# Edge-sort placement in the first part, and moving the slot-table transposes into the node QKV pipeline of the third block

A Trainium2 kernel in raw Bass, reviewed for correctness before it was run.

## The reference

~~~python
import numpy as np
import jax
import jax.numpy as jnp
def _softmax(x, axis=-1):
    return jax.nn.softmax(x, axis=axis)
def _gelu(x):
    return jax.nn.gelu(x, approximate=True)
def _silu(x):
    return jax.nn.silu(x)
def _sigmoid(x):
    return jax.nn.sigmoid(x)
def _layernorm(x, axis=-1, eps=1e-05):
    m = jnp.mean(x, axis=axis, keepdims=True)
    v = jnp.var(x, axis=axis, keepdims=True)
    return (x - m) / jnp.sqrt(v + eps)
def _scatter_add(tgt, idx, src, axis=0):
    return tgt.at[idx].add(src)
def _segment_sum(src, seg, n):
    return jax.ops.segment_sum(src, seg, n)
kernel_name = 'mk_gnn_preln_d2_gnn_r8_8c6726'
def setup_inputs(seed: int=0):
    np.random.seed(seed)
    _w = jnp.asarray
    def _rec_inputs():
        import jax
        import jax.numpy as jnp
        _gk = jax.random.key(seed)
        x = -0.0008691 + 1 * jax.random.normal(jax.random.fold_in(_gk, 1), (6250, 128), jnp.float32)
        _s = jax.random.randint(jax.random.fold_in(_gk, 2), (50000,), 0, 6250, jnp.int32)
        _d = jax.random.randint(jax.random.fold_in(_gk, 3), (50000,), 0, 6250, jnp.int32)
        _loop = jnp.arange(6250, dtype=jnp.int32)
        src = jnp.concatenate([_s, _d, _loop])
        dst = jnp.concatenate([_d, _s, _loop])
        _o = jnp.argsort(dst, stable=True)
        src = src[_o]
        dst = dst[_o]
        return (x, src, dst)
    x, src, dst = _rec_inputs()
    def _L0_gnn_setup():
        import jax, jax.numpy as jnp
        import numpy as np
        N_NODES = 1250
        N_EDGES = 80000
        IN_DIM = 128
        OUT_DIM = 128
        key = jax.random.key(seed)
        k1, k2, k3 = jax.random.split(key, 3)
        x = jax.random.normal(k1, (N_NODES, IN_DIM), dtype=jnp.float32)
        edge_index = jax.random.randint(k2, (2, N_EDGES), 0, N_NODES, dtype=jnp.int64)
        W = jax.random.normal(k3, (IN_DIM, OUT_DIM), dtype=jnp.float32) * (1.0 / np.sqrt(IN_DIM))
        b = jnp.zeros((OUT_DIM,), dtype=jnp.float32)
        return {'x': x, 'edge_index': edge_index, 'W': W, 'b': b}
    _L0_gnn_all = _L0_gnn_setup()
    _L0_gnn_in = {k: v for k, v in _L0_gnn_all.items() if k in ('W', 'b')}
    del _L0_gnn_all
    def _L1_gnn_setup():
        import jax, jax.numpy as jnp
        import numpy as np
        D_MODEL = 128
        N_HEADS = 8
        HEAD_DIM = D_MODEL // N_HEADS
        N_NODES = 6250
        N_EDGES = 80000
        key = jax.random.key(seed)
        ks = jax.random.split(key, 10)
        sd = 1.0 / np.sqrt(D_MODEL)
        return {'node_embeds': jax.random.normal(ks[0], (N_NODES, D_MODEL), dtype=jnp.float32), 'edge_index': jax.random.randint(ks[1], (2, N_EDGES), 0, N_NODES, dtype=jnp.int64), 'Wq': jax.random.uniform(ks[2], (D_MODEL, D_MODEL), jnp.float32, -sd, sd), 'bq': jax.random.uniform(ks[3], (D_MODEL,), jnp.float32, -sd, sd), 'Wk': jax.random.uniform(ks[4], (D_MODEL, D_MODEL), jnp.float32, -sd, sd), 'bk': jax.random.uniform(ks[5], (D_MODEL,), jnp.float32, -sd, sd), 'Wv': jax.random.uniform(ks[6], (D_MODEL, D_MODEL), jnp.float32, -sd, sd), 'bv': jax.random.uniform(ks[7], (D_MODEL,), jnp.float32, -sd, sd), 'gamma': jnp.ones((D_MODEL,), jnp.float32), 'beta': jnp.zeros((D_MODEL,), jnp.float32)}
    _L1_gnn_all = _L1_gnn_setup()
    _L1_gnn_in = {k: v for k, v in _L1_gnn_all.items() if k in ('Wq', 'bq', 'Wk', 'bk', 'Wv', 'bv', 'gamma', 'beta')}
    del _L1_gnn_all
    return {'x': x, 'src': src, 'dst': dst, 'L0_gnn_W': _L0_gnn_in['W'], 'L0_gnn_b': _L0_gnn_in['b'], 'L1_gnn_Wq': _L1_gnn_in['Wq'], 'L1_gnn_bq': _L1_gnn_in['bq'], 'L1_gnn_Wk': _L1_gnn_in['Wk'], 'L1_gnn_bk': _L1_gnn_in['bk'], 'L1_gnn_Wv': _L1_gnn_in['Wv'], 'L1_gnn_bv': _L1_gnn_in['bv'], 'L1_gnn_gamma': _L1_gnn_in['gamma'], 'L1_gnn_beta': _L1_gnn_in['beta']}
def reference(x, src, dst, L0_gnn_W, L0_gnn_b, L1_gnn_Wq, L1_gnn_bq, L1_gnn_Wk, L1_gnn_bk, L1_gnn_Wv, L1_gnn_bv, L1_gnn_gamma, L1_gnn_beta):
    import jax
    import jax.numpy as jnp
    def _L0_gnn_ref(x, edge_index, W, b):
        import jax, jax.numpy as jnp
        import numpy as np
        N_NODES = 1250
        N_EDGES = 80000
        IN_DIM = 128
        OUT_DIM = 128
        n = x.shape[0]
        loop = jnp.arange(n, dtype=edge_index.dtype)
        src = jnp.concatenate([edge_index[0], loop])
        dst = jnp.concatenate([edge_index[1], loop])
        xw = x @ W
        ones = jnp.ones(dst.shape, dtype=x.dtype)
        deg = jax.ops.segment_sum(ones, dst, num_segments=n)
        dinv = jnp.where(deg > 0, jax.lax.rsqrt(deg), 0.0)
        norm = dinv[src] * dinv[dst]
        msg = xw[src] * norm[:, None]
        out = jax.ops.segment_sum(msg, dst, num_segments=n) + b
        return jax.nn.relu(out)
    def _L1_gnn_ref(node_embeds, edge_index, Wq, bq, Wk, bk, Wv, bv, gamma, beta):
        import jax, jax.numpy as jnp
        import numpy as np
        D_MODEL = 128
        N_HEADS = 8
        HEAD_DIM = D_MODEL // N_HEADS
        N_NODES = 6250
        N_EDGES = 80000
        num_nodes = node_embeds.shape[0]
        rows, cols = (edge_index[0], edge_index[1])
        src = node_embeds[rows]
        tgt = node_embeds[cols]
        q = (src @ Wq.T + bq).reshape(-1, N_HEADS, HEAD_DIM)
        k = (tgt @ Wk.T + bk).reshape(-1, N_HEADS, HEAD_DIM)
        v = (tgt @ Wv.T + bv).reshape(-1, N_HEADS, HEAD_DIM)
        att = jnp.einsum('ehd,ehd->eh', q, k) / jnp.sqrt(jnp.float32(HEAD_DIM))
        exp_att = jnp.exp(jnp.clip(att, -10.0, 10.0))
        att_sum = jax.ops.segment_sum(exp_att, rows, num_segments=num_nodes)
        att_norm = exp_att / (att_sum[rows] + 1e-08)
        weighted_v = (att_norm[..., None] * v).reshape(-1, D_MODEL)
        out = jax.ops.segment_sum(weighted_v, rows, num_segments=num_nodes)
        out = out + node_embeds
        mu = jnp.mean(out, axis=-1, keepdims=True)
        var = jnp.mean(jnp.square(out - mu), axis=-1, keepdims=True)
        out = (out - mu) * jax.lax.rsqrt(var + 1e-06) * gamma + beta
        return out
    edge_index = jnp.stack([src, dst])
    h = jnp.maximum(_layernorm(x, axis=-1), 0.0)
    x = x + _L0_gnn_ref(h, edge_index, L0_gnn_W, L0_gnn_b)
    h = jnp.maximum(_layernorm(x, axis=-1), 0.0)
    x = x + _L1_gnn_ref(h, edge_index, L1_gnn_Wq, L1_gnn_bq, L1_gnn_Wk, L1_gnn_bk, L1_gnn_Wv, L1_gnn_bv, L1_gnn_gamma, L1_gnn_beta)
    return x
_drawn_inputs = setup_inputs
def setup_inputs(seed=0):
    import zlib
    import numpy as np
    out = dict(_drawn_inputs(seed))
    spreads = {'L0_gnn_b': (0.0, 0.1), 'L1_gnn_gamma': (1.0, 0.2), 'L1_gnn_beta': (0.0, 0.1)}
    factors = {'L1_gnn_Wq': 5.994, 'L1_gnn_bq': 8.0, 'L1_gnn_Wk': 5.966, 'L1_gnn_bk': 8.0}
    for name, (base, spread) in spreads.items():
        noise = np.random.default_rng([zlib.crc32(name.encode()), seed]).standard_normal(out[name].shape)
        drawn = base * np.exp(spread * noise) if base else spread * noise
        out[name] = jnp.asarray(drawn.astype(out[name].dtype))
    for name, factor in factors.items():
        out[name] = (out[name] * factor).astype(out[name].dtype)
    return out
~~~

## The kernel before

This version passed the check below.

Parts that the change does not touch are left out, as marked.

~~~python
import concourse.bass as bass
from concourse import mybir
from contextlib import ExitStack
F32, F16, BF16 = mybir.dt.float32, mybir.dt.float16, mybir.dt.bfloat16
I32, U16 = mybir.dt.int32, mybir.dt.uint16
ALU = mybir.AluOpType
ACT = mybir.ActivationFunctionType
AX = mybir.AxisListType
ds = bass.ds
P = 128
D = 128
HEADS, HD = 8, 16
NODES, EDGES = 6250, 106250
NB = -(-NODES // P)
QUAD = 4
NODE_QUADS = -(-NB // QUAD)
LAST_QUAD = NB - (NODE_QUADS - 1) * QUAD
HALF_QUADS = NODE_QUADS // 2
NT = NODE_QUADS * QUAD
SPAN = 8
GROUPS = 4
BODY = SPAN * GROUPS
BODIES = -(-EDGES // (P * BODY))
ET = BODIES * BODY
EG = BODIES * GROUPS
LAST_TILE, LAST_FILL = EDGES // P, EDGES % P
HALF, HALVES = P // 2, 2 * NB
BATCH, SLOTS = 16, 2
ROUNDS = ET // (BATCH * SLOTS)
EARLY = 21
Y_ENDS = [6, 17, 32, NT]
Y_PARTS = len(Y_ENDS)
RANK_BODIES, RANKS = 5, 2 * -(-NB // 10)
RANK_START = 5
SORT_BODIES = BODIES - RANK_BODIES
SORTS = -(-ET // (SORT_BODIES * GROUPS))
V2S = SORTS - 1
SORT_T = SORTS * GROUPS * SORT_BODIES
PART_BODIES = [SORT_BODIES - SORT_BODIES // 2, SORT_BODIES // 2]
LAST_SORTS = [max(1, min(SORTS, LAST_TILE + 1 - (SORT_T - (GROUPS - k) * SORTS))) for k in range(GROUPS)]
CUT = PART_BODIES[0] * GROUPS * SORTS
PARTS, TILES = [slice(0, CUT), slice(CUT, SORT_T)], [CUT, SORT_T - CUT]
WIDTH = [-(-n // 8) * 8 for n in (NB + CUT, NB + (LAST_TILE + 1 - CUT) + NB)]
QUADS = 4
GROUP = QUAD * QUADS
FETCHED = GROUP - QUAD
PASSES = -(-sum(WIDTH) // FETCHED)
ST = -(-(PASSES + 1) * FETCHED // P) * P
FT = -(-(PASSES + 1) * QUAD // P) * P
WINDOWS = 3
META = 8
ROW = 2 * P + META
MSG = D + HEADS
NOWHERE = 131072.0
LIN = 16
MID = 255
EPS_H, EPS_OUT, EPS_SUM = 1e-5, 1e-6, 1e-8
def build(nc, x_in, src_in, dst_in, src_by_lane_in, dst_by_lane_in, dst_rows_in, w0_in, b0_in, wqkv_in, bqkv_in, gamma_in, beta_in,
          y_tab, kv_tab, tile_tab, src_tab, low_tab, out):
    ctx = ExitStack()
    def sb(name, shape, dt=F32):
        return ctx.enter_context(nc.sbuf_tensor(name, shape, dt))
    def sem(name):
        return ctx.enter_context(nc.semaphore(name))
# ... lines 65 to 73 left out
    with ctx:
# ... lines 75 to 121 left out
        with ExitStack() as c1, nc.Block() as block:
            def sb1(name, shape, dt=F32):
                return c1.enter_context(nc.sbuf_tensor(name, shape, dt))
            def ps1(name, shape):
                return c1.enter_context(nc.psum_tensor(name, shape, F32))
# ... lines 127 to 260 left out
            def _(v):
# ... lines 262 to 282 left out
                nc.vector.tensor_scalar(bad[:, :], lane[:, :], float(LAST_FILL), 2048.0, ALU.is_ge, ALU.mult)
                nc.vector.tensor_scalar(ident[:, :], iota[:, 0:P], lane[:, :], None, ALU.is_equal).then_inc(const_ready, 1)
                v.wait_ge(const_ready, 1)
                v.wait_ge(in_dst, 16)
# ... lines 287 to 298 left out
                then(nc.vector.tensor_scalar(tmp_i[:, :], src_l, 7, None, ALU.arith_shift_right))
                nc.vector.tensor_copy(sbk[:, :], tmp_i[:, :]).then_inc(buckets_ready, 1)
                def round(i):
                    for n in range(SLOTS):
# ... lines 303 to 321 left out
                nc.vector.scalar_tensor_tensor(out=nbias[:, :], in0=mean[:, :], scalar=-1.0, in1=rstd[:, :],
                                               op0=ALU.mult, op1=ALU.mult).then_inc(norm_ready, 1)
                with v.Fori(NODE_QUADS + 1, ROUNDS) as i:
                    round(i)
# ... lines 326 to 330 left out
                then(nc.vector.tensor_tensor(fewer[:, :, :], below[:, :, 1:NB + 2], below[:, :, 0:NB + 1], ALU.subtract))
                nc.vector.tensor_tensor(count[:, :, :], fewer[:, :, 1:NB + 1], fewer[:, :, 0:NB], ALU.subtract).then_inc(count_ready, 1)
                v.wait_ge(sdeg_done, 1)
                then(nc.vector.reciprocal(dinv[:, :], deg[:, :]))
                v.wait_ge(h_done, NODE_QUADS)
                for n in range(Y_PARTS):
                    part = y_part(n)
# ... lines 338 to 364 left out
                then(nc.vector.tensor_copy(low, tiles_i[:, 1, :]))
                then(nc.vector.scalar_tensor_tensor(out=tiles_i[:, 1, :], in0=total[:, 1, :], scalar=-1.0, in1=low,
                                                    op0=ALU.add, op1=ALU.add))
                then(nc.vector.tensor_scalar(tiles_i[:, 1, :], tiles_i[:, 1, :], float(P - 1), None, ALU.max))
                then(nc.vector.tensor_scalar(tiles_i[:, :, :], tiles_i[:, :, :], 7, None, ALU.arith_shift_right))
                then(nc.vector.tensor_copy(tiles[:, :, :], tiles_i[:, :, :]))
                then(nc.vector.tensor_tensor_scan(flat(tend), flat(tiles), zeros_h[:, 0:2 * NB], 0.0, ALU.add, ALU.add))
                then(nc.vector.tensor_tensor(tiles[:, :, :], tend[:, :, :], tiles[:, :, :], ALU.subtract))
                then(nc.vector.tensor_scalar(tiles[:, 1, :], tiles[:, 1, :], tend[:, 0, NB - 1:NB], None, ALU.subtract))
                then(nc.vector.tensor_tensor(tiles[:, :, :], tiles[:, :, :], iota[:, 0:NB].unsqueeze(1).to_broadcast([P, 2, NB]), ALU.add))
                nc.vector.tensor_scalar(count[:, 0, :], low, -1.0, float(P - 1), ALU.mult, ALU.add)
                then(nc.vector.tensor_scalar(count[:, 1, :], low, -1.0, None, ALU.add))
                then(nc.vector.tensor_scalar(tiles[:, :, :], tiles[:, :, :], float(2 ** LIN + P), -float(MID * 2 ** LIN), ALU.mult, ALU.add))
                then(nc.vector.tensor_tensor(tiles[:, :, :], tiles[:, :, :], count[:, :, :], ALU.add))
                then(nc.vector.memset(first[:, :, :], 0.0))
                then(nc.vector.tensor_tensor(first[:, :, 0:NB], tiles[:, :, :], before, ALU.add))
                then(nc.vector.memset(pos, 0.0))
                v.wait_ge(in_rest, 16 * 3)
                then(nc.vector.tensor_scalar(tmp_i[:, :], src_l, P - 1, None, ALU.bitwise_and))
# ... lines 384 to 392 left out
                def more_hots(i, k, b, more):
                    nc.vector.tensor_scalar(more_rel[:, :], dst_c[:, ds(i * BODY + k * SPAN, SPAN)], base[:, ds(b, 1)], None,
                                            ALU.subtract).then_inc(more_rel_set, 1)
                    wait_positive(v, more_rel_set, more + b + 1)
                    one_hots(more_hot[:, :, :], more_rel[:, :]).then_inc(more_ready, 1)
# ... lines 398 to 408 left out
                def relative(i, k, b):
                    nc.vector.tensor_scalar(rel[:, k, :], dst_c[:, ds(i * BODY + k * SPAN, SPAN)], base[:, ds(b, 1)], None,
                                            ALU.subtract).then_inc(rel_set, 1)
                def edges(i, beside):
                    lows, highs, mores = tables(i)
                    for k in range(GROUPS):
# ... lines 415 to 418 left out
                        with v.If(hi > lo):
# ... lines 420 to 428 left out
                            more_hots(i, k, hi, more)
                        v.wait_ge(sum_done[(k - 2) % GROUPS], i + (1 if k < 2 else 2))
                        v.wait_ge(rel_set, i * GROUPS + k + 1)
                        one_hots(hot[:, k % 2, :, :], rel[:, k, :]).then_inc(hot_ready[k], 1)
                        beside(k, 0)
                        v.wait_ge(hot_ready[k], i + 2)
                        v.wait_ge(acc_done[(k - 2) % GROUPS], i + 1)
                        v.wait_ge(sum_done[before], i + (1 if k == 0 else 2))
                        add_first(lows[k], before)
                        if k < GROUPS - 1:
# ... lines 439 to 461 left out
                    edges(i, rank)
                v.wait_ge(rank_step, RANK_START + 4 * RANK_BODIES * RANKS)
                v.wait_ge(bucket_hot, RANK_BODIES * RANKS + 3)
                then(nc.vector.tensor_copy(tmp_i[:, :], pos))
                lane_of, first_of = run.bitcast(I32), first_f.bitcast(I32)
                then(nc.vector.tensor_scalar(lane_of, tmp_i[:, :], P - 1, None, ALU.bitwise_and))
                nc.vector.tensor_scalar(run[:, PARTS[0]], lane_of[:, PARTS[0]], -1.0, float(P - 1), ALU.mult, ALU.add)
                nc.vector.tensor_copy(run[:, PARTS[1]], lane_of[:, PARTS[1]])
                then(nc.vector.tensor_scalar(first_of, tmp_i[:, :], LIN, None, ALU.arith_shift_right))
                then(nc.vector.tensor_copy(first_f, first_of))
                then(nc.vector.tensor_scalar(tmp_i[:, :], tmp_i[:, :], 7, 2 ** (LIN - 7) - 1, ALU.arith_shift_right, ALU.bitwise_and))
                then(nc.vector.tensor_copy(tile_f, tmp_i[:, :]))
                then(nc.vector.scalar_tensor_tensor(out=first_f, in0=tile_f, scalar=-float(MID), in1=first_f, op0=ALU.add, op1=ALU.is_equal))
                then(nc.vector.scalar_tensor_tensor(out=pos, in0=tile_f, scalar=float(NB - 1), in1=sbk[:, :], op0=ALU.add, op1=ALU.subtract))
                then(nc.vector.tensor_tensor(tile_f, sbk[:, :], pos, ALU.subtract))
                then(nc.vector.tensor_tensor(tile_f, tile_f, first_f, ALU.mult))
                then(nc.vector.tensor_tensor(pos, pos, tile_f, ALU.add))
                then(nc.vector.tensor_scalar(tile_f, sbk[:, :], float(NB), NOWHERE, ALU.is_ge, ALU.mult))
                then(nc.vector.tensor_tensor(pos, pos, tile_f, ALU.add))
                def take_sorted(part, own, to):
                    v.wait_ge(part_done, part + 1)
                    w = WIDTH[part]
# ... lines 484 to 493 left out
                for part in range(2):
                    def sort_body(n, sorts):
                        def move(k, half):
                            if k == 0 and half == 0:
# ... lines 498 to 502 left out
                                v.wait_ge(cols_staged, n * 2 + 2)
                            v.wait_ge(moved[(k - 2) % GROUPS], n + (1 if k < 2 else 2))
                            last = None
                            for m in (range(sorts[k] // 2), range(sorts[k] // 2, sorts[k]))[half]:
# ... lines 507 to 568 left out
            def _(act):
                def sum_below(begin, end):
                    with act.Fori(begin, end) as i:
                        for n, unused in enumerate((tmp_f, away)):
# ... lines 573 to 584 left out
                nc.scalar.activation(rstd[:, :], rstd[:, :], ACT.Sqrt).then_inc(std_done, 1)
                act.wait_ge(norm_ready, 1)
                with act.Fori(0, NODE_QUADS) as n:
                    for k in range(QUAD):
# ... lines 589 to 595 left out
                for n in range(Y_PARTS):
                    part = y_part(n)
                    act.wait_ge(y_ready, n + 1)
                    nc.scalar.activation(acc[:, part, 0:D], h[:, part, :], ACT.Copy).then_inc(acc_set, 1)
                def set_idx(i, k):
                    nc.scalar.activation(idx[:, k, :], src_c[:, ds(i * BODY + k * SPAN, SPAN)], ACT.Copy).then_inc(idx_set[k], 1)
                def set_next(i, k):
                    act.wait_ge(rows_in[k], (i + 1) * (16 * SPAN))
# ... lines 604 to 607 left out
                def of_bucket(b, slot):
                    act.wait_ge(bucket_hot, b + 1)
                    nc.scalar.activation(off, sbk[:, :], ACT.Abs, bias=iota[:, ds(b, 1)], scale=-1.0).then_inc(off_ready, 1)
                    act.wait_ge(off_ready, b + 1)
                    act.wait_ge(rank_step, b * 4 + (RANK_START - 4))
                    nc.scalar.activation(ohb[slot][:, :], off, ACT.Relu, bias=1.0, scale=-1.0).then_inc(bucket_hot, 1)
                act.sem_inc(bucket_hot, 1)
                for n in range(2):
# ... lines 616 to 623 left out
                def values(n, sorts):
                    act.wait_ge(cols_staged, n * 2 + 2)
                    for k in range(GROUPS):
                        act.wait_ge(v1_ready[(k - 2) % GROUPS], n + (1 if k < 2 else 2))
                        for m in range(sorts[k]):
                            last = nc.scalar.activation(sort_t[:, k % 2, m, :], iota_h[:, 0:P], ACT.Abs,
                                                        bias=minus[:, LO, k * SORTS + m:k * SORTS + m + 1])
                        last.then_inc(t_ready, 1)
                        act.wait_ge(t_ready, n * GROUPS + k + 1)
                        act.wait_ge(moved[(k - 2) % GROUPS], n + (1 if k < 2 else 2))
                        for m in range(sorts[k]):
                            c = k * SORTS + m
# ... lines 636 to 644 left out
            def _(pe):
# ... lines 646 to 651 left out
                pe.wait_ge(const_ready, 1)
                nc.tensor.matmul(ps_sum[1][:, 0:D], zeros_h[:, 0:P], zeros_h[:, 0:D], start=True, stop=True).then_inc(sum_done[GROUPS - 1], 1)
                nc.tensor.matmul(ps_deg[0:HALF, 0:HALVES], zeros_h[:, 0:HALF], zeros_h[:, 0:HALVES], start=True, stop=False)
                with pe.Fori(0, ROUNDS) as i:
                    for n in range(SLOTS):
# ... lines 657 to 659 left out
                        last.then_inc(hot_used, 1)
                nc.tensor.matmul(ps_deg[0:HALF, 0:HALVES], zeros_h[:, 0:HALF], zeros_h[:, 0:HALVES], start=False, stop=True).then_inc(deg_done, 1)
                pe.wait_ge(deg_ready, 1)
                for n in range(2):
# ... lines 664 to 672 left out
                nc.tensor.matmul(ps_cnt[:, 0:2 * NB], ones[:, :], edges_of, start=True, stop=True)
                nc.tensor.matmul(ps_cnt[:, 2 * NB:4 * NB], lower[:, :], edges_of, start=True, stop=True).then_inc(count_done, 1)
                def sums(ps, k, hots, done):
                    for n in range(SPAN):
# ... lines 677 to 730 left out
        with ExitStack() as c3, nc.Block() as block:
            def sb3(name, shape, dt=F32):
                return c3.enter_context(nc.sbuf_tensor(name, shape, dt))
            def ps3(name, shape):
                return c3.enter_context(nc.psum_tensor(name, shape, F32))
            by_slot = sb3("by_slot", [P, (ST + FT) // P, ROW])
            flat_slots = by_slot[:, :, :].rearrange("p g c -> p (g c)")
            halves = dst_t[:, :].bitcast(F16)
            src_h = halves[:, 0:ST + FT].rearrange("p (g c) -> p g c", c=P)
            low_h = halves[:, ST + FT:ST + 2 * FT].rearrange("p (g c) -> p g c", c=P)
            in_quads = lambda t: t.rearrange("p (s k d) -> p s k d", s=2, k=QUAD)
            a, aT = in_quads(flat_slots[:, 0:2 * QUAD * D]), in_quads(flat_slots[:, 2 * QUAD * D:4 * QUAD * D])
            h2 = in_quads(src_t[:, 0:2 * QUAD * D])
            hT = sb3("hT", [D, 2, QUAD, P])
            TG = ST // P
            tabs = by_tile[0:1, :].bitcast(I32)
            fetched_tab, filled_tab, window_tab = tabs[:, 0:ST], tabs[:, ST:ST + FT], tabs[:, ST + FT:ST + 2 * FT]
            rows_of_tiles = by_tile[:, :].rearrange("p (g c) -> p g c", c=ROW)
            filled_dst = hT[:, :, :, :].rearrange("p s k d -> p (s k) d")
            LOW, HIGH, TIDX, NARROW, RANK, BEFORE, MOVE, FILL = range(8)
# ... lines 751 to 756 left out
            ps_t = [ps3(f"ps_t{k}", [P, QUAD, P]) for k in range(2)]
            ps_w = [ps3(f"ps_w{k}", [P, QUAD, D]) for k in range(2)]
            ps_qkv = [ps3(f"ps_qkv{k}", [P, 512]) for k in range(QUAD)]
            a_ready, a_turned, aT_ready, w_done, x1_done, agg = (
                sem("a_ready"), sem("a_turned"), sem("aT_ready"), sem("w_done"), sem("x1_done"), sem("agg"))
            norms_before = 1
            h2_ready, h2_turned, h2_kept, hT_ready, qkv_done, kv_kept = (
                sem("h2_ready"), sem("h2_turned"), sem("h2_kept"), sem("hT_ready"), sem("qkv_done"), sem("kv_kept"))
            stored, beta_added = sem("node_rows_stored"), sem("beta_added")
            tiles_turned, narrow_ready, prefix_done, slots_ready, scattered, slots_in, slots_turned, tables_in = (
                sem("tiles_turned"), sem("narrow_ready"), sem("prefix_done"), sem("slots_ready"),
                sem("scattered"), sem("slots_in"), sem("slots_turned"), sem("tables_in"))
            halves_made, halves_stored = sem("halves_made"), sem("halves_stored")
            half, rest = slice(0, HALF_QUADS * QUAD), slice(HALF_QUADS * QUAD, NT)
            flat = lambda t: t[:, :, :].rearrange("p k d -> p (k d)")
            dst_banks = [(dst_t[:, 0:512], flat(ps_w[0])), (dst_t[:, 512:ST], flat(ps_w[1]))]
            src_banks = [(src_t[:, 0:512], ps_qkv[1]), (src_t[:, 512:ST], ps_qkv[2]), (src_t[:, ST:ST + FT], ps_qkv[3])]
            BIAS_ROWS = 2 * 32 + 1
            REST_PAIR = (HALF_QUADS - 1) // 2
            nothing = lambda: None
            def pairs(engine, end, pair, stops):
                begin = 0
                for stop in sorted(stops) + [end]:
# ... lines 780 to 783 left out
                    begin = stop
            def quads(engine, step, stops={}):
                def pair(i):
                    for s in range(2):
# ... lines 788 to 792 left out
                step(full, full % 2, full // 2, LAST_QUAD)
            def quads_ahead(engine, first, second, stops={}, before_last=nothing):
                def both(n, s, tiles):
                    first(n + 1, 1 - s, tiles)
# ... lines 797 to 809 left out
            def _(act):
# ... lines 811 to 818 left out
                def keep_aT(n, s, tiles):
                    act.wait_ge(a_turned, n + 3)
                    act.wait_ge(w_done, n + 1)
                    nc.scalar.activation(aT[:, s, 0:tiles, :], ps_t[s][:, 0:tiles, :], ACT.Copy).then_inc(aT_ready, 1)
                def deviation(n, part):
                    act.wait_ge(var_ready, norms_before + n + 1)
                    nc.scalar.activation(rstd[:, part], rstd[:, part], ACT.Sqrt).then_inc(std_done, 1)
                quads_ahead(act, scale, keep_aT, before_last=lambda: deviation(0, half))
                act.wait_ge(norm_ready, norms_before + 1)
                def normal(n, s, tiles):
                    act.wait_ge(h2_turned, n + 1)
                    act.wait_ge(h2_kept, n + 1)
                    for k in range(tiles):
                        j = n * QUAD + k
                        last = nc.scalar.activation(h2[:, s, k, :], x[:, ds(j, 1), :], ACT.Relu, bias=nbias[:, ds(j, 1)],
                                                    scale=rstd[:, ds(j, 1)])
                    last.then_inc(h2_ready, 1)
                def keep_hT(n, s, tiles):
                    act.wait_ge(h2_turned, n + 3)
                    act.wait_ge(qkv_done, n * QUAD + QUAD)
                    nc.scalar.activation(hT[:, s, 0:tiles, :], ps_t[s][:, 0:tiles, :], ACT.Copy).then_inc(hT_ready, 1)
                def passes_in_order():
                    by_pass = lambda tab, per_pass: tab[:, 0:(PASSES + 1) * per_pass].rearrange("p (i k) -> p i k", k=per_pass)
                    here, ahead = slice(0, PASSES + 1), slice(1, PASSES + 2)
                    act.wait_ge(tables_in, 16 * 3)
                    for to, of in ((pass_tab[:, ahead, 0:QUAD], by_pass(fetched_tab, FETCHED)[:, :, 2 * QUAD:FETCHED]),
# ... lines 845 to 848 left out
                        nc.scalar.activation(to, of, ACT.Copy)
                def halve_slots():
                    act.wait_ge(slots_in, 16)
                    nc.scalar.activation(src_h, by_slot[:, :, 0:P], ACT.Copy).then_inc(halves_made, 1)
                    nc.scalar.activation(low_h, by_slot[:, ST // P:(ST + FT) // P, P:2 * P], ACT.Copy).then_inc(halves_made, 1)
                    act.wait_ge(halves_made, 2)
                    act.dma_start(src_tab.rearrange("(g p) c -> p g c", p=P), src_h).then_inc(halves_stored, 16)
                    act.dma_start(low_tab.rearrange("(g p) c -> p g c", p=P), low_h).then_inc(halves_stored, 16)
                quads_ahead(act, normal, keep_hT, {REST_PAIR - 1: lambda: deviation(1, rest),
                                                   REST_PAIR: lambda: act.wait_ge(norm_ready, norms_before + 2)})
                halve_slots()
                act.wait_ge(halves_stored, 16 * 2)
                for n, (to, bank) in enumerate((*dst_banks, *src_banks)):
                    act.wait_ge(slots_turned, n + 1)
                    nc.scalar.activation(to, bank[:, 0:to.shape[1]], ACT.Copy)
                passes_in_order()
            @block.tensor
            def _(pe):
                pe.sem_inc(a_turned, 2)
                pe.sem_inc(w_done, 2)
                pe.sem_inc(h2_turned, 2)
                pe.sem_inc(qkv_done, 2 * QUAD)
                for n in range(4):
                    for k in range(4):
                        last = nc.tensor.transpose(ps_qkv[n][:, k * P:(k + 1) * P], by_tile[:, (n * 4 + k) * P:(n * 4 + k + 1) * P], ident[:, :])
                last.then_inc(tiles_turned, 1)
                def turn(n, s, tiles, rows, ready, kept, turned):
                    pe.wait_ge(ready, n + 1)
                    pe.wait_ge(kept, n + 1)
                    for k in range(tiles):
                        last = nc.tensor.transpose(ps_t[s][:, k, :], rows(n, s, k), ident[:, :])
# ... lines 880 to 890 left out
                nc.tensor.matmul(flat_w[:, 0:TG], lower[:, :], slots[:, NARROW, :], start=True, stop=True)
                nc.tensor.matmul(flat_w[:, TG:2 * TG], ones[:, :], slots[:, NARROW, :], start=True, stop=True).then_inc(prefix_done, 1)
                def qkv(n, s, tiles):
                    pe.wait_ge(hT_ready, n + 3)
                    for k in range(tiles):
                        pe.wait_ge(kv_kept, n * QUAD + k + 1)
                        nc.tensor.matmul(ps_qkv[k][:, 0:3 * D], hT[:, s, k, :], wqkv[:, :], start=True, stop=True)\
                            .then_inc(qkv_done, 1)
                quads_ahead(pe, lambda n, s, tiles: turn(n, s, tiles, lambda n, s, k: h2[:, s, k, :], h2_ready, hT_ready, h2_turned), qkv)
                pe.wait_ge(slots_in, 16)
                pe.wait_ge(kv_kept, (NODE_QUADS - 1) * QUAD + QUAD)
                for of, banks in ((P, dst_banks), (0, src_banks)):
                    for n, (to, bank) in enumerate(banks):
                        for k in range(to.shape[1] // P):
                            last = nc.tensor.transpose(bank[:, k * P:(k + 1) * P], by_slot[:, n * 4 + k, of:of + P], ident[:, :])
                        last.then_inc(slots_turned, 1)
            @block.gpsimd
            def _(pool):
                pool.wait_ge(a_ready, HALF_QUADS)
                nc.gpsimd.memset(acc[:, half, :], 0.0)
                pool.wait_ge(agg, HALF_QUADS * QUAD)
                moments(nc.gpsimd, pool_then, EPS_H, half).then_inc(var_ready, 1)
                pool.wait_ge(a_ready, NODE_QUADS)
                nc.gpsimd.memset(acc[:, rest, :], 0.0)
                pool.wait_ge(agg, NB)
# ... lines 916 to 922 left out
                def add_beta(n, s, i, tiles):
                    pool.wait_ge(h2_ready, n + 1)
                    part = ds(n * QUAD, tiles)
                    nc.gpsimd.tensor_tensor(x[:, part, :], x[:, part, :], beta[:, :].unsqueeze(1).to_broadcast([P, tiles, D]),
                                            ALU.add).then_inc(beta_added, 1)
                quads(pool, add_beta)
            @block.vector
            def _(v):
                v.sem_inc(x1_done, 2)
                v.sem_inc(h2_kept, 2)
                v.sem_inc(kv_kept, QUAD)
                of = lambda n: slots[:, n, :]
                src_of, dst_of = rows_of_tiles[:, :, 0:P], rows_of_tiles[:, :, P:2 * P]
                v.wait_ge(tiles_turned, 1)
                for n in range(2):
                    part = slice(n * 4, n * 4 + 4)
# ... lines 939 to 959 left out
                def normalise(n, part):
                    v.wait_ge(std_done, norms_before + n + 1)
                    then(nc.vector.reciprocal(rstd[:, part], rstd[:, part]))
                    nc.vector.scalar_tensor_tensor(out=nbias[:, part], in0=mean[:, part], scalar=-1.0, in1=rstd[:, part],
                                                   op0=ALU.mult, op1=ALU.mult).then_inc(norm_ready, 1)
                full = NODE_QUADS - 2
                def two_x(i):
# ... lines 967 to 1001 left out
                nc.vector.tensor_tensor(dst_of, dst_of, of(MOVE).unsqueeze(2).to_broadcast([P, TG, P]), ALU.add).then_inc(slots_ready, 1)
                then(nc.vector.tensor_scalar(twelves[:, :], iota[0:1, 0:PASSES], float(FETCHED), None, ALU.mult))
                then(nc.vector.tensor_scalar(twelves[:, :], twelves[:, :], fetched[0:1, 1:2], None, ALU.is_lt, ALU.add,
                                             accum_out=fetched[0:1, 0:1]))
                then(nc.vector.tensor_copy(passes_tab[:, 0:1], fetched[0:1, 0:1]))
                then(nc.vector.tensor_scalar(passes_tab[:, 1:2], passes_tab[:, 0:1], -1.0, None, ALU.add))
                def keep_input(n, s):
                    v.wait_ge(h2_ready, n + 1)
                    nc.vector.tensor_copy(h[:, ds(n * QUAD, QUAD), :], h2[:, s, :, :]).then_inc(h2_kept, 1)
                def keep_qkv(n, s, i, tiles):
                    if not (isinstance(n, int) and n == NODE_QUADS - 1):
                        keep_input(n + 1, 1 - s)
                    for k in range(tiles):
                        j = n * QUAD + k
                        v.wait_ge(qkv_done, j + 2 * QUAD + 1)
                        nc.vector.tensor_tensor(q[:, ds(j, 1), :], ps_qkv[k][:, 0:D].unsqueeze(1), bqkv[:, 0:D].unsqueeze(1), ALU.add)
                        nc.vector.tensor_tensor(kv_s[:, ds(j, 1), :], ps_qkv[k][:, D:3 * D].unsqueeze(1), bqkv[:, D:3 * D].unsqueeze(1),
                                                ALU.add).then_inc(kv_kept, 1)
                keep_input(0, 0)
                quads(v, keep_qkv, {REST_PAIR - 1: lambda: normalise(1, rest)})
            @block.sync
            def _(sp):
                def store(n, s, i, tiles):
                    sp.wait_ge(kv_kept, n * QUAD + QUAD + tiles)
                    part = ds(n * QUAD, tiles)
                    sp.dma_start(kv_tab[ds(n * (QUAD * P), tiles * P), :].rearrange("(k p) d -> p k d", p=P), kv_s[:, part, :])\
                        .then_inc(stored, 16)
                    sp.wait_ge(beta_added, n + 1)
                    sp.dma_start(out[:, part, :], x[:, part, :]).then_inc(stored, 16)
                def load_slots():
                    sp.wait_ge(scattered, 16 * TG)
                    sp.wait_ge(w_done, NODE_QUADS + 2)
                    sp.dma_start(by_slot[:, :, :], tile_tab.rearrange("(g p) c -> p g c", p=P)).then_inc(slots_in, 16)
                    numbers = tile_tab.bitcast(I32)
                    for to, of, n in ((fetched_tab, slice(0, ST), 0), (filled_tab, slice(ST, ST + FT), 0), (window_tab, slice(ST, ST + FT), 1)):
                        sp.dma_start(to, numbers[of, 2 * P + n:2 * P + n + 1].rearrange("i c -> c i"),
                                     allow_slow_non_contiguous=True).then_inc(tables_in, 16)
                quads(sp, store, {REST_PAIR + 2: load_slots})
                sp.wait_ge(stored, 16 * 2 * NODE_QUADS)
                sp.wait_ge(tables_in, 16 * 3)
        with ExitStack() as c4, nc.Block() as block:
            def sb4(name, shape, dt=F32):
                return c4.enter_context(nc.sbuf_tensor(name, shape, dt))
            def ps4(name, shape):
                return c4.enter_context(nc.psum_tensor(name, shape, F32))
# ... lines 1047 to 1084 left out
            def _(sp):
# ... lines 1086 to 1094 left out
                for u in range(QUADS - 1):
                    load_src(passes, u, lambda semaphore, value: wait_positive(sp, semaphore, value))
            @block.gpsimd
            def _(pool):
# ... lines 1099 to 1109 left out
            def _(v):
# ... lines 1111 to 1148 left out
                def add_sums(i, u, k, b):
# ... lines 1150 to 1157 left out
                    nc.vector.tensor_tensor(acc[:, ds(b, 1), :], acc[:, ds(b, 1), :],
                                            ps_m[u % 2][k // 2][:, k % 2:k % 2 + 1, 0:MSG],
                                            ALU.add).then_inc(tile_added if k < QUAD - 1 else acc_done[u], 1)
                def run_pass(i, begun):
                    buckets = of_pass(mybir.EngineType.DVE, i, slice(0 if begun else 2 * QUAD, GROUP))
# ... lines 1163 to 1208 left out
            def _(act):
                act.sem_inc(off_made, 2)
                def set_idx(i, u):
                    nc.scalar.activation(idx[:, u, :], dst_t[:, columns(i, u)], ACT.Copy).then_inc(idx_set[u], 1)
                def copy_filled(i, half):
                    act.wait_ge(fill_done, i * QUAD + half * 2 + 2)
                    act.wait_ge(msg_ready[QUADS - 1], i + 1)
                    nc.scalar.activation(rows[:, QUADS - 1, half * 2:half * 2 + 2, :], ps_kv[:, :, :], ACT.Copy).then_inc(filled, 1)
                def distance(i, u):
                    act.wait_ge(src_in[u % 2], i * (16 * QUADS // 2) + 16 * (u // 2 + 1))
                    if u > 0:
                        act.wait_ge(hotT_ready[u - 1], i + 1)
                    elif not (isinstance(i, int) and i == 0):
                        act.wait_ge(hotT_ready[QUADS - 1], i)
                    nc.scalar.activation(ps_off[:, :], from_src[u % 2], ACT.Abs, bias=minus_lane[:, :]).then_inc(off_made, 1)
                def hot_of_src(i, u):
                    act.wait_ge(off_made, i * QUADS + u + 3)
# ... lines 1226 to 1229 left out
                    nc.scalar.activation(hotT[:, u % 2, :, :], ps_off[:, :].rearrange("p (k d) -> p k d", k=QUAD), ACT.Relu,
                                         bias=1.0, scale=-1.0).then_inc(hotT_ready[u], 1)
                load_low(act, 0)
                for u in range(QUADS - 1):
# ... lines 1234 to 1260 left out
            def _(pe):
                def expand(i, u, buckets):
                    pe.wait_ge(hotT_ready[u], i + 1)
                    pe.wait_ge(prod_done[(u - 2) % QUADS], i + 2 if u >= 2 else i + 1)
                    for k in range(QUAD):
                        last = nc.tensor.matmul(ps_q[u % 2][:, k, :], hotT[:, u % 2, k, :], q[:, ds(buckets[k], 1), :],
                                                start=True, stop=True)
                    last.then_inc(q_ready[u], 1)
                def sums(i, u):
                    pe.wait_ge(hot_ready[u], i + 1)
                    pe.wait_ge(msg_ready[u], i + 2)
                    pe.wait_ge(acc_done[(u - 2) % QUADS], i + 2 if u >= 2 else i + 1)
                    for k in range(QUAD):
                        last = nc.tensor.matmul(ps_m[u % 2][k // 2][:, k % 2, 0:MSG], hot[:, u, k, :], msg[:, u, k, :],
                                                start=True, stop=True)
                    last.then_inc(sum_done[u], 1)
                def fill(i, k, low):
                    low = nc.s_assert_within(low, 0, NB - WINDOWS,
                                             skip_runtime_bounds_check_because="the chip takes the minimum of it and of this bound")
# ... lines 1280 to 1298 left out
        with ExitStack() as c5, nc.Block() as block:
            den = c5.enter_context(nc.sbuf_tensor("den", [P, NT, HEADS], F32))
# ... lines 1301 to 1307 left out
            def _(v):
# ... lines 1309 to 1324 left out
                def normalise(n, part):
                    v.wait_ge(std_done, norms_before + n + 1)
                    then(nc.vector.reciprocal(rstd[:, part], rstd[:, part]))
                    nc.vector.scalar_tensor_tensor(out=nbias[:, part], in0=mean[:, part], scalar=-1.0, in1=rstd[:, part],
# ... lines 1329 to 1415 left out
def kernel(**inputs):
# ... lines 1417 to 1443 left out
    args = {n: nc.dram_tensor(n, a.shape, mybir.dt.from_np(a.dtype), kind="ExternalInput").ap() for n, a in arrays.items()}
    args["y_tab"] = nc.dram_tensor("y_tab", (NB * P, D), F32, kind="Internal").ap()
    args["tile_tab"] = nc.dram_tensor("tile_tab", (ST + FT, ROW), F32, kind="Internal").ap()
    args["src_tab"] = nc.dram_tensor("src_tab", (ST + FT, P), mybir.dt.float16, kind="Internal").ap()
    args["low_tab"] = nc.dram_tensor("low_tab", (FT, P), mybir.dt.float16, kind="Internal").ap()
    args["kv_tab"] = nc.dram_tensor("kv_tab", (NB * P, 2 * D), F32, kind="Internal").ap()
    args["out"] = nc.dram_tensor("out", (P, NB, D), F32, kind="ExternalOutput").ap()
# ... lines 1451 to 1454 left out
~~~

## The change

The first part of the edge sort now fills whole tiles first and leaves its partial tile last. The tile that a bucket's two parts share then holds neighbouring destinations and needs no reversed lanes. In the third block ScalarE writes the normalised input straight into `h`, which removes the `h2` double buffer and the VectorE copy. The slot table is loaded earlier, and its transposes go through the two `ps_w` banks between node quads instead of after all of them, with `slots_kept` handing the banks back.

~~~diff
--- before.py
+++ after.py
@@ -367,15 +367,17 @@
                                                     op0=ALU.add, op1=ALU.add))
                 then(nc.vector.tensor_scalar(tiles_i[:, 1, :], tiles_i[:, 1, :], float(P - 1), None, ALU.max))
                 then(nc.vector.tensor_scalar(tiles_i[:, :, :], tiles_i[:, :, :], 7, None, ALU.arith_shift_right))
                 then(nc.vector.tensor_copy(tiles[:, :, :], tiles_i[:, :, :]))
+                then(nc.vector.tensor_scalar(count[:, 0, :], tiles[:, 0, :], float(2 ** LIN), None, ALU.mult))
                 then(nc.vector.tensor_tensor_scan(flat(tend), flat(tiles), zeros_h[:, 0:2 * NB], 0.0, ALU.add, ALU.add))
                 then(nc.vector.tensor_tensor(tiles[:, :, :], tend[:, :, :], tiles[:, :, :], ALU.subtract))
                 then(nc.vector.tensor_scalar(tiles[:, 1, :], tiles[:, 1, :], tend[:, 0, NB - 1:NB], None, ALU.subtract))
                 then(nc.vector.tensor_tensor(tiles[:, :, :], tiles[:, :, :], iota[:, 0:NB].unsqueeze(1).to_broadcast([P, 2, NB]), ALU.add))
-                nc.vector.tensor_scalar(count[:, 0, :], low, -1.0, float(P - 1), ALU.mult, ALU.add)
+                then(nc.vector.tensor_scalar(tiles[:, :, :], tiles[:, :, :], float(2 ** LIN + P), -float(MID * 2 ** LIN), ALU.mult, ALU.add))
+                then(nc.vector.tensor_tensor(tiles[:, 0, :], tiles[:, 0, :], count[:, 0, :], ALU.add))
+                nc.vector.memset(count[:, 0, :], -1.0)
                 then(nc.vector.tensor_scalar(count[:, 1, :], low, -1.0, None, ALU.add))
-                then(nc.vector.tensor_scalar(tiles[:, :, :], tiles[:, :, :], float(2 ** LIN + P), -float(MID * 2 ** LIN), ALU.mult, ALU.add))
                 then(nc.vector.tensor_tensor(tiles[:, :, :], tiles[:, :, :], count[:, :, :], ALU.add))
                 then(nc.vector.memset(first[:, :, :], 0.0))
                 then(nc.vector.tensor_tensor(first[:, :, 0:NB], tiles[:, :, :], before, ALU.add))
                 then(nc.vector.memset(pos, 0.0))
@@ -464,16 +466,17 @@
                 v.wait_ge(bucket_hot, RANK_BODIES * RANKS + 3)
                 then(nc.vector.tensor_copy(tmp_i[:, :], pos))
                 lane_of, first_of = run.bitcast(I32), first_f.bitcast(I32)
                 then(nc.vector.tensor_scalar(lane_of, tmp_i[:, :], P - 1, None, ALU.bitwise_and))
-                nc.vector.tensor_scalar(run[:, PARTS[0]], lane_of[:, PARTS[0]], -1.0, float(P - 1), ALU.mult, ALU.add)
-                nc.vector.tensor_copy(run[:, PARTS[1]], lane_of[:, PARTS[1]])
+                nc.vector.tensor_copy(run, lane_of)
                 then(nc.vector.tensor_scalar(first_of, tmp_i[:, :], LIN, None, ALU.arith_shift_right))
                 then(nc.vector.tensor_copy(first_f, first_of))
                 then(nc.vector.tensor_scalar(tmp_i[:, :], tmp_i[:, :], 7, 2 ** (LIN - 7) - 1, ALU.arith_shift_right, ALU.bitwise_and))
                 then(nc.vector.tensor_copy(tile_f, tmp_i[:, :]))
                 then(nc.vector.scalar_tensor_tensor(out=first_f, in0=tile_f, scalar=-float(MID), in1=first_f, op0=ALU.add, op1=ALU.is_equal))
-                then(nc.vector.scalar_tensor_tensor(out=pos, in0=tile_f, scalar=float(NB - 1), in1=sbk[:, :], op0=ALU.add, op1=ALU.subtract))
+                for part in range(2):
+                    then(nc.vector.scalar_tensor_tensor(out=pos[:, PARTS[part]], in0=tile_f[:, PARTS[part]], scalar=float(NB - part),
+                                                        in1=sbk[:, PARTS[part]], op0=ALU.add, op1=ALU.subtract))
                 then(nc.vector.tensor_tensor(tile_f, sbk[:, :], pos, ALU.subtract))
                 then(nc.vector.tensor_tensor(tile_f, tile_f, first_f, ALU.mult))
                 then(nc.vector.tensor_tensor(pos, pos, tile_f, ALU.add))
                 then(nc.vector.tensor_scalar(tile_f, sbk[:, :], float(NB), NOWHERE, ALU.is_ge, ALU.mult))
@@ -734,14 +737,13 @@
             def ps3(name, shape):
                 return c3.enter_context(nc.psum_tensor(name, shape, F32))
             by_slot = sb3("by_slot", [P, (ST + FT) // P, ROW])
             flat_slots = by_slot[:, :, :].rearrange("p g c -> p (g c)")
-            halves = dst_t[:, :].bitcast(F16)
+            halves = src_t[:, 0:ST].bitcast(F16)
             src_h = halves[:, 0:ST + FT].rearrange("p (g c) -> p g c", c=P)
             low_h = halves[:, ST + FT:ST + 2 * FT].rearrange("p (g c) -> p g c", c=P)
             in_quads = lambda t: t.rearrange("p (s k d) -> p s k d", s=2, k=QUAD)
             a, aT = in_quads(flat_slots[:, 0:2 * QUAD * D]), in_quads(flat_slots[:, 2 * QUAD * D:4 * QUAD * D])
-            h2 = in_quads(src_t[:, 0:2 * QUAD * D])
             hT = sb3("hT", [D, 2, QUAD, P])
             TG = ST // P
             tabs = by_tile[0:1, :].bitcast(I32)
             fetched_tab, filled_tab, window_tab = tabs[:, 0:ST], tabs[:, ST:ST + FT], tabs[:, ST + FT:ST + 2 * FT]
@@ -759,19 +761,21 @@
             ps_qkv = [ps3(f"ps_qkv{k}", [P, 512]) for k in range(QUAD)]
             a_ready, a_turned, aT_ready, w_done, x1_done, agg = (
                 sem("a_ready"), sem("a_turned"), sem("aT_ready"), sem("w_done"), sem("x1_done"), sem("agg"))
             norms_before = 1
-            h2_ready, h2_turned, h2_kept, hT_ready, qkv_done, kv_kept = (
-                sem("h2_ready"), sem("h2_turned"), sem("h2_kept"), sem("hT_ready"), sem("qkv_done"), sem("kv_kept"))
+            h2_ready, h2_turned, hT_ready, qkv_done, kv_kept = (
+                sem("h2_ready"), sem("h2_turned"), sem("hT_ready"), sem("qkv_done"), sem("kv_kept"))
+            slots_kept = sem("slots_kept")
             stored, beta_added = sem("node_rows_stored"), sem("beta_added")
             tiles_turned, narrow_ready, prefix_done, slots_ready, scattered, slots_in, slots_turned, tables_in = (
                 sem("tiles_turned"), sem("narrow_ready"), sem("prefix_done"), sem("slots_ready"),
                 sem("scattered"), sem("slots_in"), sem("slots_turned"), sem("tables_in"))
             halves_made, halves_stored = sem("halves_made"), sem("halves_stored")
             half, rest = slice(0, HALF_QUADS * QUAD), slice(HALF_QUADS * QUAD, NT)
             flat = lambda t: t[:, :, :].rearrange("p k d -> p (k d)")
             dst_banks = [(dst_t[:, 0:512], flat(ps_w[0])), (dst_t[:, 512:ST], flat(ps_w[1]))]
-            src_banks = [(src_t[:, 0:512], ps_qkv[1]), (src_t[:, 512:ST], ps_qkv[2]), (src_t[:, ST:ST + FT], ps_qkv[3])]
+            src_banks = [(src_t[:, 0:512], flat(ps_w[0])), (src_t[:, 512:ST], flat(ps_w[1])), (src_t[:, ST:ST + FT], flat(ps_w[0]))]
+            SLOTS_PAIR = 4
             BIAS_ROWS = 2 * 32 + 1
             REST_PAIR = (HALF_QUADS - 1) // 2
             nothing = lambda: None
             def pairs(engine, end, pair, stops):
@@ -825,17 +829,15 @@
                     nc.scalar.activation(rstd[:, part], rstd[:, part], ACT.Sqrt).then_inc(std_done, 1)
                 quads_ahead(act, scale, keep_aT, before_last=lambda: deviation(0, half))
                 act.wait_ge(norm_ready, norms_before + 1)
                 def normal(n, s, tiles):
-                    act.wait_ge(h2_turned, n + 1)
-                    act.wait_ge(h2_kept, n + 1)
                     for k in range(tiles):
                         j = n * QUAD + k
-                        last = nc.scalar.activation(h2[:, s, k, :], x[:, ds(j, 1), :], ACT.Relu, bias=nbias[:, ds(j, 1)],
+                        last = nc.scalar.activation(h[:, ds(j, 1), :], x[:, ds(j, 1), :], ACT.Relu, bias=nbias[:, ds(j, 1)],
                                                     scale=rstd[:, ds(j, 1)])
                     last.then_inc(h2_ready, 1)
                 def keep_hT(n, s, tiles):
-                    act.wait_ge(h2_turned, n + 3)
+                    act.wait_ge(h2_turned, n + 1)
                     act.wait_ge(qkv_done, n * QUAD + QUAD)
                     nc.scalar.activation(hT[:, s, 0:tiles, :], ps_t[s][:, 0:tiles, :], ACT.Copy).then_inc(hT_ready, 1)
                 def passes_in_order():
                     by_pass = lambda tab, per_pass: tab[:, 0:(PASSES + 1) * per_pass].rearrange("p (i k) -> p i k", k=per_pass)
@@ -853,21 +855,25 @@
                     nc.scalar.activation(low_h, by_slot[:, ST // P:(ST + FT) // P, P:2 * P], ACT.Copy).then_inc(halves_made, 1)
                     act.wait_ge(halves_made, 2)
                     act.dma_start(src_tab.rearrange("(g p) c -> p g c", p=P), src_h).then_inc(halves_stored, 16)
                     act.dma_start(low_tab.rearrange("(g p) c -> p g c", p=P), low_h).then_inc(halves_stored, 16)
+                def keep_slots(begin, banks):
+                    for n, (to, bank) in enumerate(banks):
+                        act.wait_ge(slots_turned, begin + n + 1)
+                        nc.scalar.activation(to, bank[:, 0:to.shape[1]], ACT.Copy).then_inc(slots_kept, 1)
+                def keep_sources():
+                    act.wait_ge(halves_stored, 16 * 2)
+                    keep_slots(2, src_banks[0:2])
                 quads_ahead(act, normal, keep_hT, {REST_PAIR - 1: lambda: deviation(1, rest),
-                                                   REST_PAIR: lambda: act.wait_ge(norm_ready, norms_before + 2)})
-                halve_slots()
-                act.wait_ge(halves_stored, 16 * 2)
-                for n, (to, bank) in enumerate((*dst_banks, *src_banks)):
-                    act.wait_ge(slots_turned, n + 1)
-                    nc.scalar.activation(to, bank[:, 0:to.shape[1]], ACT.Copy)
+                                                   REST_PAIR: lambda: act.wait_ge(norm_ready, norms_before + 2),
+                                                   SLOTS_PAIR: halve_slots, SLOTS_PAIR + 1: lambda: keep_slots(0, dst_banks)},
+                            before_last=keep_sources)
                 passes_in_order()
+                keep_slots(4, src_banks[2:3])
             @block.tensor
             def _(pe):
                 pe.sem_inc(a_turned, 2)
                 pe.sem_inc(w_done, 2)
-                pe.sem_inc(h2_turned, 2)
                 pe.sem_inc(qkv_done, 2 * QUAD)
                 for n in range(4):
                     for k in range(4):
                         last = nc.tensor.transpose(ps_qkv[n][:, k * P:(k + 1) * P], by_tile[:, (n * 4 + k) * P:(n * 4 + k + 1) * P], ident[:, :])
@@ -895,16 +901,29 @@
                     for k in range(tiles):
                         pe.wait_ge(kv_kept, n * QUAD + k + 1)
                         nc.tensor.matmul(ps_qkv[k][:, 0:3 * D], hT[:, s, k, :], wqkv[:, :], start=True, stop=True)\
                             .then_inc(qkv_done, 1)
-                quads_ahead(pe, lambda n, s, tiles: turn(n, s, tiles, lambda n, s, k: h2[:, s, k, :], h2_ready, hT_ready, h2_turned), qkv)
-                pe.wait_ge(slots_in, 16)
-                pe.wait_ge(kv_kept, (NODE_QUADS - 1) * QUAD + QUAD)
-                for of, banks in ((P, dst_banks), (0, src_banks)):
+                def turn_slots(of, first, banks, kept):
+                    pe.wait_ge(slots_in, 16)
                     for n, (to, bank) in enumerate(banks):
+                        if kept > 0:
+                            pe.wait_ge(slots_kept, kept + n)
                         for k in range(to.shape[1] // P):
-                            last = nc.tensor.transpose(bank[:, k * P:(k + 1) * P], by_slot[:, n * 4 + k, of:of + P], ident[:, :])
+                            last = nc.tensor.transpose(bank[:, k * P:(k + 1) * P], by_slot[:, (first + n) * 4 + k, of:of + P], ident[:, :])
                         last.then_inc(slots_turned, 1)
+                def turn_h(n):
+                    tiles = QUAD if n < NODE_QUADS - 1 else LAST_QUAD
+                    turn(n, n % 2, tiles, lambda n, s, k: h[:, n * QUAD + k, :], h2_ready, hT_ready, h2_turned)
+                turn_h(0)
+                for n in range(NODE_QUADS):
+                    if n == 2 * SLOTS_PAIR:
+                        turn_slots(P, 0, dst_banks, 0)
+                    if n == 2 * SLOTS_PAIR + 2:
+                        turn_slots(0, 0, src_banks[0:2], 1)
+                    if n < NODE_QUADS - 1:
+                        turn_h(n + 1)
+                    qkv(n, n % 2, QUAD if n < NODE_QUADS - 1 else LAST_QUAD)
+                turn_slots(0, 2, src_banks[2:3], 3)
             @block.gpsimd
             def _(pool):
                 pool.wait_ge(a_ready, HALF_QUADS)
                 nc.gpsimd.memset(acc[:, half, :], 0.0)
@@ -928,9 +947,8 @@
                 quads(pool, add_beta)
             @block.vector
             def _(v):
                 v.sem_inc(x1_done, 2)
-                v.sem_inc(h2_kept, 2)
                 v.sem_inc(kv_kept, QUAD)
                 of = lambda n: slots[:, n, :]
                 src_of, dst_of = rows_of_tiles[:, :, 0:P], rows_of_tiles[:, :, P:2 * P]
                 v.wait_ge(tiles_turned, 1)
@@ -1004,21 +1022,15 @@
                 then(nc.vector.tensor_scalar(twelves[:, :], twelves[:, :], fetched[0:1, 1:2], None, ALU.is_lt, ALU.add,
                                              accum_out=fetched[0:1, 0:1]))
                 then(nc.vector.tensor_copy(passes_tab[:, 0:1], fetched[0:1, 0:1]))
                 then(nc.vector.tensor_scalar(passes_tab[:, 1:2], passes_tab[:, 0:1], -1.0, None, ALU.add))
-                def keep_input(n, s):
-                    v.wait_ge(h2_ready, n + 1)
-                    nc.vector.tensor_copy(h[:, ds(n * QUAD, QUAD), :], h2[:, s, :, :]).then_inc(h2_kept, 1)
                 def keep_qkv(n, s, i, tiles):
-                    if not (isinstance(n, int) and n == NODE_QUADS - 1):
-                        keep_input(n + 1, 1 - s)
                     for k in range(tiles):
                         j = n * QUAD + k
                         v.wait_ge(qkv_done, j + 2 * QUAD + 1)
                         nc.vector.tensor_tensor(q[:, ds(j, 1), :], ps_qkv[k][:, 0:D].unsqueeze(1), bqkv[:, 0:D].unsqueeze(1), ALU.add)
                         nc.vector.tensor_tensor(kv_s[:, ds(j, 1), :], ps_qkv[k][:, D:3 * D].unsqueeze(1), bqkv[:, D:3 * D].unsqueeze(1),
                                                 ALU.add).then_inc(kv_kept, 1)
-                keep_input(0, 0)
                 quads(v, keep_qkv, {REST_PAIR - 1: lambda: normalise(1, rest)})
             @block.sync
             def _(sp):
                 def store(n, s, i, tiles):
@@ -1035,9 +1047,9 @@
                     numbers = tile_tab.bitcast(I32)
                     for to, of, n in ((fetched_tab, slice(0, ST), 0), (filled_tab, slice(ST, ST + FT), 0), (window_tab, slice(ST, ST + FT), 1)):
                         sp.dma_start(to, numbers[of, 2 * P + n:2 * P + n + 1].rearrange("i c -> c i"),
                                      allow_slow_non_contiguous=True).then_inc(tables_in, 16)
-                quads(sp, store, {REST_PAIR + 2: load_slots})
+                quads(sp, store, {REST_PAIR: load_slots})
                 sp.wait_ge(stored, 16 * 2 * NODE_QUADS)
                 sp.wait_ge(tables_in, 16 * 3)
         with ExitStack() as c4, nc.Block() as block:
             def sb4(name, shape, dt=F32):
~~~

## The check

The check is the build for the chip, then a run in the instruction-level simulator with its race detector on. The run must end, and the outputs must be finite and agree with the reference within bounds. The ways it can end:

A. it passes
B. a data race: two accesses to the same memory (SBUF, PSUM or DRAM) that nothing orders, a PSUM bank conflict among them
C. a semaphore race: a wait that different increments can meet, or an increment or clear that is not ordered with a wait and can change what the wait sees
D. deadlock or hang: instructions wait on each other for ever, whether the build finds the cycle, the simulator stops, or the run times out
E. NaN or inf turns up in an output or on the way
F. wrong values: finite, but they differ from the reference by more than the check allows
G. a read of memory that was never written or still holds another tile's data, or an access out of bounds
H. the build refuses the kernel: no space, an operand or instruction that the hardware rules do not allow, or a check of the builder such as low-precision accumulation
I. the chip stops the program with an error

## The review, before the run

**Constants.** NB=49, NODE_QUADS=13, LAST_QUAD=1, CUT=440, ST=1024, FT=384, REST_PAIR=2, SLOTS_PAIR=4.

**Sort encoding: safe.**
- The base tile of part 0 becomes t0+tiles0, through `count[:, 0, :]` = tiles0·2^16, taken before the scan.
- Ranks count from 1, so -1 starts at lane 0.
- Full tiles t0+j land at NB+prefix+j, which matches `float(NB - part)`.
- The largest magnitude is 255·65536+1, below 2^24. The tile field stays under 489·128+127 < 65536. This assumes `count` is F32, as its use with `ones` and `lower` suggests.
- The `memset` without `then` is followed by a `then` on the same engine, as in the old code.

**`h` written by ScalarE: probably safe.** PE waits for `h2_ready`, and `keep_hT` now waits for `h2_turned` ≥ n+1, which matches the removed `sem_inc`. Tiles 49 to 51 keep older, finite data. VectorE uses `hT` as `filled_dst`. `keep_hT(0)` was already ordered after it through `norm_ready`, so losing `h2_kept` adds no new exposure there.

**`halves` in `src_t`: safe.** It uses 1792 of 2048 fp16 columns. `keep_sources` waits for both stores before it overwrites them.

**`by_slot` loaded earlier: safe.** `load_slots` still waits for `scattered` and for `w_done` ≥ 15, so `a`, `aT` and the scatter source are free. It needs only quads 0 to 3 stored, and PE asks for `slots_in` at n=8, so there is no cycle. VectorE's reads of `ps_w` precede `slots_ready`, hence `slots_in`.

**`ps_w` hand-over, if each helper runs once: sound.**
- `slots_turned` reaches 2, 4 and 5.
- `slots_kept` is awaited at 1 and 2 for the first two source banks, and at 3 for the last.
- ScalarE keeps the destination banks before `normal(11)`, and PE refills them at n=10 before `turn_h(11)`.

**Least trusted: the stop at `SLOTS_PAIR + 1`.** `quads_ahead` works one quad ahead and treats the short quad separately. Its uniform loop can therefore cover only n=0..9, which makes `end` = (13-2)//2 = 5. The new dictionary has stops 1, 2, 4 and 5.

`pairs` iterates `for stop in sorted(stops) + [end]`, which gives 1, 2, 4, 5, 5. No earlier stop equalled `end`: ScalarE used 1 and 2, and SP used 4 against an end of 6. Four lines of that loop body are not shown.

- If they call the stop through a lookup such as `stops.get(stop, nothing)()` or `if stop in stops`, `keep_slots(0, dst_banks)` is emitted twice.
- If they skip the call at `end`, it is never emitted, and PE waits for `slots_kept` for ever.
- Without a guard there is also an empty `Fori(5, 5)`.
- Only a form keyed on `begin`, or one that pops the stop, runs it once.

With two calls, ScalarE increments `slots_kept` four times. PE's wait for 1 is met by the first copy of `ps_w[0]`, so PE then transposes sources into `ps_w[0]`. ScalarE's second read of the same bank has not been ordered before that write. The same holds for `ps_w[1]` at 2. The Trainium skill's page "PSUM — Partial Sum Buffer" says two engines on one bank and quadrant collide without arbitration. The second copy could also put source numbers into `dst_t`. The final wait for 3 would be met too early as well.

**Other counts.** `qkv_done`, `kv_kept`, `hT_ready` and `norm_ready` are unchanged and consistent. The semaphore total is unchanged.

Chances: A 0.36, B 0.39, C 0.03, D 0.10, E 0.01, F 0.04, G 0.02, H 0.04, I 0.01.

Forecast: B.

## The result

The version failed with a data race.

~~~text
RaceCondition: Single-core race (core 0)
WRITE(dst_t) without proper synchronization with prior op WRITE(dst_t) which is Activation instruction #2239, but this WRITE is only synchronized with Activation instructions through #2232.
Prior Instruction I-5628 : ACT Activation wait:S[slots_turned]>=1 out=[dt.float32@dst_t_set:[[1024, 128], [1, 512]]] in=[dt.float32@ps_w0_set:[[512, 128], [1, 512]], 0, 1, 0] func=ActivationFunctionType.Copy  update:S[slots_kept]++1
Current Instruction I-5632 : ACT Activation wait:S[slots_turned]>=1 out=[dt.float32@dst_t_set:[[1024, 128], [1, 512]]] in=[dt.float32@ps_w0_set:[[512, 128], [1, 512]], 0, 1, 0] func=ActivationFunctionType.Copy  update:S[slots_kept]++1
~~~

## The repair

A later version passed the same check. Against the failing version:

~~~diff
--- before.py
+++ after.py
@@ -768,19 +768,19 @@
             stored, beta_added = sem("node_rows_stored"), sem("beta_added")
             tiles_turned, narrow_ready, prefix_done, slots_ready, scattered, slots_in, slots_turned, tables_in = (
                 sem("tiles_turned"), sem("narrow_ready"), sem("prefix_done"), sem("slots_ready"),
                 sem("scattered"), sem("slots_in"), sem("slots_turned"), sem("tables_in"))
             halves_made, halves_stored = sem("halves_made"), sem("halves_stored")
             half, rest = slice(0, HALF_QUADS * QUAD), slice(HALF_QUADS * QUAD, NT)
             flat = lambda t: t[:, :, :].rearrange("p k d -> p (k d)")
             dst_banks = [(dst_t[:, 0:512], flat(ps_w[0])), (dst_t[:, 512:ST], flat(ps_w[1]))]
             src_banks = [(src_t[:, 0:512], flat(ps_w[0])), (src_t[:, 512:ST], flat(ps_w[1])), (src_t[:, ST:ST + FT], flat(ps_w[0]))]
-            SLOTS_PAIR = 4
+            SLOTS_PAIR = 3
             BIAS_ROWS = 2 * 32 + 1
             REST_PAIR = (HALF_QUADS - 1) // 2
             nothing = lambda: None
             def pairs(engine, end, pair, stops):
                 begin = 0
                 for stop in sorted(stops) + [end]:
                     if stop > begin:
                         with engine.Fori(begin, stop) as i:
                             pair(i)
~~~

## Why

**The fault.** One stop of ScalarE's third-block loop fell on the loop's end, so its action was emitted twice. The lines are `SLOTS_PAIR = 4`, the entry `SLOTS_PAIR + 1: lambda: keep_slots(0, dst_banks)`, and `for stop in sorted(stops) + [end]:` in `pairs`.

**The arithmetic.**
- `NODE_QUADS` is 13, and quad 12 holds only one tile.
- `quads_ahead` calls `first(n + 1, ...)` beside `second(n, ...)`. Uniform steps with full quads on both sides are therefore n=0 to 10, which is five whole pairs with n=10 left over. That gives `end` = 5; the lines that compute it are left out.
- ScalarE's stops are 1, 2, 4 and 5, so the list walked is 1, 2, 4, 5, 5.
- The repair's context shows that `if stop > begin:` skips an empty `Fori`. One line of the loop body before `begin = stop` stays hidden, and it must run the stop's action. At the second 5 no loop is made, but the action runs again.

**How the message comes about.** Instructions I-5628 and I-5632 are the same copy under two numbers: both read `ps_w0`, write the first 512 columns of `dst_t`, wait for `slots_turned` at 1 and add 1 to `slots_kept`. The source asks for that copy once. Their numbers lie four apart, which fits two back-to-back calls with no loop between.

The second copy's wait was already met before the first copy ran. It therefore shows nothing about the first copy's completion, and nothing on ScalarE waits for `slots_kept`. The checker finds the second write ordered only after Activation instruction #2232, while the first write is #2239. It reports two unordered writes to `dst_t`.

**What else the double call does.** It raises `slots_kept` to 4 where PE's code counts on 2.
- PE's waits for 1 and 2 are met by the first call, so PE may refill `ps_w` while ScalarE still has a second read of those banks to make.
- PE's last wait, for 3, is met by the doubled increments alone, so by itself it no longer shows that a source bank has been copied. PE reaches it only after `qkv` of the last quad, whose `hT_ready` wait follows ScalarE's copies in `keep_sources`.

The run stopped at the earlier write pair, so neither of these was shown by the tool.

**The repair.** The only changed line is `SLOTS_PAIR = 3`. ScalarE's stops become 1, 2, 3 and 4, all below 5, so `keep_slots(0, dst_banks)` is emitted once. `slots_kept` then stands at 2 when the destination banks are done, and PE's waits for 1, 2 and 3 mean what they say.

The same constant moves PE's calls from n=8 and n=10 to n=6 and n=8, so both sides stay in step. `load_slots` stays at `REST_PAIR` and is still early enough. This is a cure, since the duplicate copy and the surplus increments are gone and the later version passed. The other lines of that diff are context.

`pairs` itself still repeats any action whose stop equals `end`. Guarding it there would also work by reading; not run. Whether `keep_slots(0, dst_banks)` could move to `before_last` depends on where the lines left out call that hook, since PE waits for `slots_kept` before `turn_h(11)`.

**Not settled.** The evidence does not show the exact form of the hidden line or which operation #2232 is. Nor does it show whether the failing version would have given wrong values.

## On a chip

The reported pair alone would probably do no harm: the Trainium skill's page "PSUM — Partial Sum Buffer" calls ScalarE's queue strict FIFO, and both copies write the same bytes as long as the bank is unchanged. The surplus `slots_kept` increments could do harm, because by the code PE may write `ps_w` while ScalarE reads it again, and that page says such a collision is not arbitrated and corrupts data; `dst_t` could also receive source numbers. No run above shows this.

## The review in hindsight

The forecast was right, and so was the cause. The deciding step was to work out `end` as 5 and compare it with the new stops: "`pairs` iterates `for stop in sorted(stops) + [end]`, which gives 1, 2, 4, 5, 5." Noting that "No earlier stop equalled `end`" explained why the older version had not met the trap. The lines that could have settled double call against no call were left out, so holding chances for both B and D was fair.

There is one real flaw. Having derived "With two calls", the review went to PE refilling `ps_w` as the race and treated `dst_t` only as a place for wrong numbers. It did not compare the two copies with each other. Both write `dst_t` from one engine, both wait only for `slots_turned`, and ScalarE never waits for `slots_kept`. The printed diff shows that, and it is the pair the checker reported first. The surplus increments were counted correctly.

## What to carry to other kernels

When a change adds an action at a numbered stop of a split loop, work out the loop's end and compare every stop with it; a helper that walks the stops and then the end can emit the action twice. Repeat the comparison for each engine, since a loop that works one step ahead can end earlier than a plain one. A doubled action also doubles its semaphore increments, so recount every wait on that semaphore. Two ScalarE writes to the same bytes of a buffer still need an order that the race detector can see.
